# A change to a kernel

A Trainium2 kernel in raw Bass. Each change is traced through the code before it is run; then its result is given, and at the end why.

## The inputs

The reference program's inputs, by name, type and shape:

~~~text
x: float32 [3125, 256]
src: int32 [53125]
dst: int32 [53125]
edge_weight1: float32 [53125, 1]
node_vec1: float32 [3125, 1]
L0_gnn_att_w1: float32 [513, 256]
L0_gnn_att_b1: float32 [256]
L0_gnn_att_w2: float32 [256, 1]
L0_gnn_att_b2: float32 [1]
L0_gnn_mlp_w1: float32 [256, 256]
L0_gnn_mlp_b1: float32 [256]
L0_gnn_mlp_w2: float32 [256, 256]
L0_gnn_mlp_b2: float32 [256]
~~~

## The kernel

This version passes the check below. Parts that the changes do not touch are left out, as marked.

~~~python
import concourse.bass as bass
from concourse import mybir
from contextlib import ExitStack
def hyperbolic_gnn_layer(nc, x, src, dst, dist, att_w1, att_b1, att_w2, att_b2,
                         mlp_w1, mlp_b1, mlp_w2, mlp_b2, out):
    fp32 = mybir.dt.float32
    bf16 = mybir.dt.bfloat16
    i32 = mybir.dt.int32
    ALU = mybir.AluOpType
    ACT = mybir.ActivationFunctionType
    AX = mybir.AxisListType
    N, D = x.shape
    E = src.shape[0]
    P = 128
    NP = 125
    NB = N // NP
    EC = E // NP
    PAIR = 2 * P
    TG = 16
    PG = TG // 2
    LAG = 12
    NPAIR = (E + NB * (PAIR - 1)) // PAIR
    NG = -(-NPAIR // PG)
    assert NB * NP == N and EC * NP == E and NG % 2 == 1
    NPAIR = NG * PG
    J = 2 * NPAIR
    EPS = 1e-7
    SELF_MAX = -1.0000001
    MAGIC = 12582912.0
    NQ = -(-NB // 4)
    CHAIN = 11
    CHAIN_A = 6
    SC = 19
    MOVED = 140
    HOT = 4
    assert MOVED % HOT == 0 and (EC - MOVED) % SC == 0
    SCATTERS = (EC - MOVED) // SC
    LOW = 64
    WORD = 4096
    assert N < WORD
    ROOT50 = 50.0 ** 0.5
    sorted_dram = nc.dram_tensor("sorted_edges", (P * J, 2), fp32).ap()
    node_dram = nc.dram_tensor("node_rows", (N, 2 * D), fp32).ap()
    ctx = ExitStack()
    with ctx:
        def sb(name, shape, dt=fp32):
            return ctx.enter_context(nc.sbuf_tensor(name, shape, dt))
        def pb(name, shape, dt=fp32):
            return ctx.enter_context(nc.psum_tensor(name, shape, dt))
        def sem(name):
            return ctx.enter_context(nc.semaphore(name))
        parts = [sb(f"node_part{k}", [P, NB, 2 * D], bf16) for k in range(3)]
        sums = sb("sums", [P, NB, D])
# ... lines 54 to 59 left out
        weighted = sb("weighted", [P, 2, 2, P])
# ... lines 61 to 63 left out
        square_out = sb("square_out", [P, 2, D], bf16)
# ... lines 65 to 69 left out
        before = sb("before", [P, P])
# ... lines 71 to 76 left out
        bucket_of = sb("bucket_of", [1, NPAIR + 1], i32)
# ... lines 78 to 84 left out
        small = sb("small", [P, 24, NB])
        counts = sb("counts", [P, NB])
        off = sb("off", [P, 5, NB])
        stats = sb("stats", [P, 2, 6])
        meanvar = sb("meanvar", [P, NB, 2])
        sort = sums[:, :, :].rearrange("p b d -> p (b d)")
        def col(k):
            return sort[0:NP, k * EC:(k + 1) * EC]
        src_i = col(0).bitcast(i32)
        dst_i = col(1).bitcast(i32)
        dist_in = col(2)
        src_f, buck, local, pos, ind, scan, tmp = (col(k) for k in range(3, 10))
        pos_i, lo_i, hi_i, row_i = (col(k).bitcast(i32) for k in (0, 7, 8, 0))
        ones_row = col(14)
        rec_src = sort[0:NP, 10 * EC:12 * EC].rearrange("p (t c) -> p t c", c=2)
        slot_f, tile_f = src_f, tmp
        word_parts = (col(12), col(14), col(13))
        dst_f = col(13)
        dist_terms = (col(4), col(5), col(6))
        rough = col(7).bitcast(bf16)[:, 0:EC]
        flat_recs = recs[:, :, :].rearrange("p j c -> p (j c)")
# ... lines 106 to 112 left out
        xin = tangents[0:NP, :, :, :].rearrange("p a t d -> p (a t) d")[:, 0:NB, :]
# ... lines 114 to 124 left out
        pair_iota = sb("pair_iota", [1, NPAIR])
        pair_acc = sb("pair_acc", [1, NPAIR])
        slot_idx = sb("slot_idx", [P, 2, SC], i32)
        slot_rec = sb("slot_rec", [P, 2, SC, 2])
        def quad_buffers(k):
            flat = parts[k][:, :, :].rearrange("p b d -> p (b d)").bitcast(fp32)
            return [flat[:, i * 1024:(i + 1) * 1024].rearrange("p (c n) -> p c n", c=2) for i in range(2)]
# ... lines 132 to 134 left out
        def quad(q):
            return range(4 * q, min(NB, 4 * q + 4))
        h_ps, z_ps, turn_ps, agg_ps = ([pb(f"{name}_ps{k}", [P, 2 * D]) for k in range(2)]
                                       for name in ("h", "z", "turn", "agg"))
        at_ps = [t[:, 0:P].bitcast(bf16) for t in turn_ps]
        def two(bank):
            return bank[:, :].rearrange("p (k d) -> p k d", k=2)
        s = {}
        for name in (
                "edges_in", "weights_in", "x_in", "mlp_in",
                "consts_ready", "pool_step", "pool_turn", "defaults", "w1_zeroed", "w1c_split", "tails_zero", "table_tails",
                "fill_out", "vec", "counted", "count_ps", "sort_done", "slot_filled",
                "scattered0", "scattered1", "recs_in", "tile_iota",
                "terms_ready", "hots_built", "hots_scaled", "hots_used", "recs_ready", "base_done",
                "var_ready", "std_ready", "h_ready", "sq_setup", "theta_ready", "root_ready",
                "log_arg", "log_ready", "coef_ready", "ht_ps", "ht_sb", "pq_ps", "pf_ready",
                "part0", "rest_ready", "part1", "part2", "q_ready", "h_out", "q_out",
                "buckets_ready", "idx_ready", *(f"gath{j}" for j in range(PG)), "onehots", "at_ready",
                "at_copied", "expanded", "silu_done", "neg_done", "mink_done", "xy_done",
                "u_ready", "sq_done", "dot_done", "w_vec", "w_act", "weighted_ready",
                "agg_summed", "agg_added", "h_back", "x_back", "tail_agg", "self_u", "self_sq",
# ... lines 156 to 158 left out
        def wait(eng, name, value):
            if not (isinstance(value, int) and value <= 0):
                eng.wait_ge(s[name], value)
        block = ctx.enter_context(nc.Block())
        def groups(eng, body):
            for g in range(3):
                body((0, g))
            with eng.Fori(1, (NG - 1) // 2) as i:
                body((i, 1))
                body((i, 2))
        def at(g, per, plus):
            i, o = g
            return per * o + plus if isinstance(i, int) else i * (2 * per) + (per * o + plus)
        def pair(g, j, n):
            return (g[0], g[1] + (j + n) // PG), (j + n) % PG
        def there(g):
            return not (isinstance(g[0], int) and g[1] < 0)
        def pairs_left(per_pair):
            for n in range(LAG):
                per_pair(*pair((0, NG - 1), PG - LAG, n))
        @block.sync
        def _(sp):
            for a, d in ((src, src_i), (dst, dst_i), (dist, dist_in)):
                sp.dma_start(d, a.rearrange("(p t) -> p t", p=NP)).then_inc(s["edges_in"], 16)
            sp.dma_start(xin, x.rearrange("(b l) d -> l b d", l=NP)).then_inc(s["x_in"], 16)
            for half in range(2):
                sp.dma_start(w1[:, :, half * D:(half + 1) * D],
                             att_w1[half * D:(half + 1) * D, :].rearrange("(c p) d -> p c d", p=P)) \
                    .then_inc(s["weights_in"], 16)
            for a, d in ((att_w1[2 * D:2 * D + 1, :], w1c), (att_b1[None, :], b1row),
                         (att_w2.rearrange("d o -> o d"), w2row), (mlp_b2[None, :], mb2row)):
                sp.dma_start(d[:, :], a.broadcast_to((P, D))).then_inc(s["weights_in"], 16)
            for c in range(2):
                sp.dma_start(mb1col[:, c:c + 1], mlp_b1[c * P:(c + 1) * P][:, None]).then_inc(s["weights_in"], 16)
            sp.dma_start(b2col[:, :], att_b2[None, :].broadcast_to((P, 1))).then_inc(s["weights_in"], 16)
            sp.wait_ge(s["defaults"], 1)
            sp.dma_start(sorted_dram.rearrange("(p j) c -> p (j c)", p=P),
                         flat_recs[:, 0:2 * J]).then_inc(s["fill_out"], 16)
            sp.wait_ge(s["tails_zero"], 1)
            sp.wait_ge(s["w1c_split"], 1)
            for k in range(3):
                sp.dma_start(parts[k][NP:P, :, D:2 * D],
                             w1c_parts[NP:P, k, None, :].broadcast_to((P - NP, NB, D))).then_inc(s["table_tails"], 16)
            rows = node_dram.rearrange("(b l) d -> l b d", l=NP)
            sp.wait_ge(s["h_ready"], 1)
            sp.dma_start(rows[:, :, 0:D], h).then_inc(s["h_out"], 16)
            sp.wait_ge(s["q_ready"], NB)
            sp.dma_start(rows[:, :, D:2 * D], xin).then_inc(s["q_out"], 16)
            sp.wait_ge(s["scattered0"], 16 * SC * ((SCATTERS + 1) // 2))
            sp.wait_ge(s["scattered1"], 16 * SC * (SCATTERS // 2))
            sp.wait_ge(s["hots_built"], 4 * MOVED)
            sp.wait_ge(s["hots_scaled"], 4 * MOVED)
            sp.dma_start(raw.rearrange("p j c -> p (j c)"),
                         sorted_dram.rearrange("(p j) c -> p (j c)", p=P)).then_inc(s["recs_in"], 16)
            sp.wait_ge(s["expanded"], NPAIR)
            sp.wait_ge(s["u_ready"], J)
            sp.dma_start(h, rows[:, :, 0:D]).then_inc(s["h_back"], 16)
            for a, d in ((mlp_w1, mw1), (mlp_w2, mw2)):
                sp.dma_start(d, a.rearrange("(c p) d -> p c d", p=P)).then_inc(s["mlp_in"], 16)
            sp.wait_ge(s["agg_summed"], NPAIR)
            sp.wait_ge(s["sq_done"], J)
            sp.dma_start(xin, x.rearrange("(b l) d -> l b d", l=NP)).then_inc(s["x_back"], 16)
            sp.wait_ge(s["out_ready"], 1)
            sp.dma_start(out.rearrange("(b l) d -> l b d", l=NP), xin).then_inc(s["out_done"], 16)
            sp.wait_ge(s["out_done"], 16)
        @block.gpsimd
        def _(pool):
            n = [0]
            def step(ins):
                n[0] += 1
                ins.then_inc(s["pool_step"], 1)
                pool.wait_ge(s["pool_step"], n[0])
            g = nc.gpsimd
            step(g.memset(recs[:, :, :], 0.0))
            pool.nop().then_inc(s["defaults"], 1)
            step(g.memset(ones[:, :], 1.0))
            step(g.affine_select(out=ident[:, :], in_=ones[:, :], compare_op=ALU.is_equal, fill=0.0, base=0,
# ... lines 236 to 241 left out
            step(g.iota(iota_f[:, :], pattern=[[1, P]], base=0, channel_multiplier=0,
                        allow_small_or_imprecise_dtypes=True))
            step(g.tensor_copy(iota_b[:, :], iota_f[:, :]))
            pool.nop().then_inc(s["consts_ready"], 1)
            pool.wait_ge(s["weights_in"], 16 * 9)
            g.memset(w1[0:1, 0, :], 0.0).then_inc(s["w1_zeroed"], 1)
            for k in range(3):
                step(g.memset(parts[k][96:P, :, :], 0.0))
            pool.nop().then_inc(s["tails_zero"], 1)
            pool.wait_ge(s["sort_done"], 1)
            pool.wait_ge(s["fill_out"], 16)
            g.iota(tile_iota, pattern=[[1, J]], base=0, channel_multiplier=0,
                   allow_small_or_imprecise_dtypes=True).then_inc(s["tile_iota"], 1)
            def scatter(i, slot, first_use, count):
                base = i * (2 * SC) + slot * SC
                if not first_use:
                    pool.wait_ge(s[f"scattered{slot}"], count * (16 * SC))
                g.tensor_copy(slot_idx[0:NP, slot, :], row_i[:, bass.ds(base, SC)]).then_inc(s["slot_filled"], 1)
                g.tensor_copy(slot_rec[0:NP, slot, :, :], rec_src[:, bass.ds(base, SC), :]).then_inc(s["slot_filled"], 1)
                pool.wait_ge(s["slot_filled"], i * 4 + 2 * slot + 2)
                pool.nop().then_inc(s["pool_turn"], 1)
                for c in range(SC):
                    g.indirect_dma_start(sorted_dram,
                                         bass.IndirectOffsetOnAxis(ap=slot_idx[0:NP, slot, c:c + 1], axis=0),
                                         slot_rec[0:NP, slot, c, :], None).then_inc(s[f"scattered{slot}"], 16)
# ... lines 267 to 280 left out
            def gather(gr):
                for j in range(PG):
                    wait(pool, "expanded", at(gr, PG, j + 1 - PG))
                    wait(pool, "u_ready", at(gr, TG, 2 * j + 2 - TG))
                    g.tensor_copy(idx_now[:, j, :], dst_of[:, bass.ds(at(gr, TG, 2 * j), 2)]) \
                        .then_inc(s["idx_ready"], 1)
                    pool.wait_ge(s["idx_ready"], at(gr, PG, j + 1))
                    pool.nop().then_inc(s["pool_turn"], 1)
                    for k in range(2):
                        g.indirect_dma_start(gathered[:, j, k, :], None, node_dram,
                                             bass.IndirectOffsetOnAxis(ap=idx_now[:, j, k:k + 1], axis=0)) \
                            .then_inc(s[f"gath{j}"], 16)
            groups(pool, gather)
        @block.tensor
        def _(pe):
            t = nc.tensor
            pe.wait_ge(s["consts_ready"], 1)
            pe.wait_ge(s["counted"], 1)
            t.matmul(agg_ps[0][0:NP, 0:NB], before[0:NP, 0:NP], counts[0:NP, :], start=True, stop=True)
            t.matmul(agg_ps[1][:, 0:NB], ones[0:NP, :], counts[0:NP, :], start=True, stop=True).then_inc(s["count_ps"], 1)
            pe.wait_ge(s["weights_in"], 16 * 9)
            pe.wait_ge(s["h_ready"], 1)
            pe.wait_ge(s["w1_zeroed"], 1)
            def turn(b):
                wait(pe, "ht_sb", b - 1)
                for c in range(2):
                    last = t.transpose(turn_ps[b % 2][:, c * NP:(c + 1) * NP], h[:, b, c * P:(c + 1) * P],
                                       ident[0:NP, 0:NP])
                last.then_inc(s["ht_ps"], 1)
            def move_column(c, slot, first=False, last=False):
                pe.wait_ge(s["hots_built"], c * 4 + 4)
                pe.wait_ge(s["hots_scaled"], c * 4 + 4)
                for k in range(6):
                    ins = t.matmul(agg_ps[k // 3][:, 0:J], slot_val[0:NP, slot, k, :], tile_hot[0:NP, slot, :],
                                   start=(first and k % 3 == 0), stop=(last and k % 3 == 2))
                ins.then_inc(s["hots_used"], 1)
            turn(0)
            for b in range(NB):
# ... lines 319 to 332 left out
                    move_column(i * HOT + slot, slot)
            for slot in range(HOT):
                move_column(MOVED - HOT + slot, slot, last=(slot == HOT - 1))
            bucket = [t.alloc_register(f"pe_bucket{j}") for j in range(2)]
            pe.wait_ge(s["buckets_ready"], 1)
            pe.wait_ge(s["part2"], NB)
            pe.wait_ge(s["table_tails"], 48)
            pe.wait_ge(s["sq_setup"], NB)
            def turn_onehots(gr, j):
                slot, ring = j % 2, (gr[1] % 2) * TG + 2 * j
                wait(pe, "onehots", at(gr, 3 * PG, 3 * j + 3))
                wait(pe, "at_copied", at(gr, PG, j - 1))
                for k in range(2):
                    last = t.transpose(at_ps[slot][:, k * P:(k + 1) * P], onehot[:, ring + k, :], ident_b[:, :])
                last.then_inc(s["at_ready"], 1)
            def load_bucket(gr, j):
                t.reg_load(bucket[j % 2], bucket_of[0:1, bass.ds(at(gr, PG, j), 1)])
# ... lines 350 to 365 left out
            def add_up(gr, j):
                if not there(gr):
                    return
                slot, par = j % 2, gr[1] % 2
                wait(pe, "weighted_ready", at(gr, TG, 2 * j + 2))
                wait(pe, "agg_added", at(gr, PG, j + 1))
                for k in range(2):
                    last = t.matmul(agg_ps[slot][0:NP, 0:D], weighted[:, slot, k, 0:NP],
                                    tangents[:, par, 2 * j + k, :], start=(k == 0), stop=(k == 1))
                last.then_inc(s["agg_summed"], 1)
            def pe_group(gr):
                for j in range(PG):
                    expand(gr, j)
                    turn_onehots(*pair(gr, j, 2))
                    load_bucket(*pair(gr, j, 1))
                    add_up(*pair(gr, j, -LAG))
# ... lines 382 to 388 left out
            def turn_sums(q):
                wait(pe, "t_sb", 2 * q)
                for c in range(2):
                    for n, b in enumerate(quad(q)):
                        last = t.transpose(turn_ps[c][:, n * NP:(n + 1) * NP], sums[0:NP, b, c * P:(c + 1) * P],
                                           ident[0:NP, 0:NP])
                last.then_inc(s["t_ps"], 1)
# ... lines 396 to 411 left out
                        last = t.matmul(agg_ps[b % 2][0:NP, 0:D], hidT[q % 2][:, f, n * NP:(n + 1) * NP],
                                        mw2[:, f, :], start=(f == 0), stop=(f == 1))
                    last.then_inc(s["m2_ps"], 1)
        @block.scalar
        def _(act):
            a = nc.scalar
            act.wait_ge(s["var_ready"], 1)
            a.activation(small[0:NP, 1, :], small[0:NP, 0, :], ACT.Sqrt).then_inc(s["std_ready"], 1)
            act.wait_ge(s["h_ready"], 1)
            act.wait_ge(s["base_done"], 1)
            for b in range(NB):
                wait(act, "sq_setup", b - 1)
                a.activation(square_out[0:NP, b % 2, 0:D - 1], h[:, b, 1:D], ACT.Square,
                             accum_out=small[0:NP, 2, b:b + 1]).then_inc(s["sq_setup"], 1)
            act.wait_ge(s["theta_ready"], 1)
            act.wait_ge(s["sq_setup"], NB)
            a.activation(small[0:NP, 6, :], small[0:NP, 5, :], ACT.Sqrt).then_inc(s["root_ready"], 1)
            a.activation(small[0:NP, 7, :], small[0:NP, 2, :], ACT.Sqrt).then_inc(s["root_ready"], 1)
            act.wait_ge(s["log_arg"], 1)
            a.activation(small[0:NP, 9, :], small[0:NP, 8, :], ACT.Ln).then_inc(s["log_ready"], 1)
            act.wait_ge(s["coef_ready"], 1)
            act.wait_ge(s["tails_zero"], 1)
            def scale_column(c, slot, first_use=False):
                if not first_use:
                    act.wait_ge(s["hots_used"], c + (1 - HOT))
                act.wait_ge(s["hots_built"], c * 4 + 1)
                for k in range(2, 6):
                    part = (*word_parts, *dist_terms)[k]
                    a.activation(slot_val[0:NP, slot, k, :], slot_hot[0:NP, slot, :], ACT.Copy,
                                 scale=part[:, bass.ds(c + (EC - MOVED), 1)]).then_inc(s["hots_scaled"], 1)
            def copy_turn(b):
                act.wait_ge(s["ht_ps"], b + 1)
                wait(act, "pq_ps", b - 1)
                a.activation(hT[:, b % 2, 0:2 * NP], turn_ps[b % 2][:, 0:2 * NP], ACT.Copy).then_inc(s["ht_sb"], 1)
            def second_part(b):
                act.wait_ge(s["rest_ready"], 2 * b + 2)
                a.activation(parts[1][0:NP, b, :].rearrange("p (a d) -> p a d", a=2), rest[0:NP, :, :], ACT.Copy) \
                    .then_inc(s["part1"], 1)
# ... lines 450 to 469 left out
            def copy_turned(gr, j):
                slot = j % 2
                wait(act, "at_ready", at(gr, PG, j + 1))
                wait(act, "expanded", at(gr, PG, j - 1))
                a.activation(onehot_t[:, slot, :, :].rearrange("p k e -> p (k e)"), at_ps[slot], ACT.Copy) \
                    .then_inc(s["at_copied"], 1)
            def hidden_layer(gr, j):
                slot = j % 2
                wait(act, "expanded", at(gr, PG, j + 1))
                wait(act, "dot_done", at(gr, TG, 2 * j - 2))
                a.activation(hidden[:, slot, :, :], two(z_ps[slot]), ACT.Silu) \
                    .then_inc(s["silu_done"], 1)
            def square_tangents(gr, j):
                if not there(gr):
                    return
                par = gr[1] % 2
                for k in range(2):
                    wait(act, "u_ready", at(gr, TG, 2 * j + k + 1))
                    wait(act, "sq_done", at(gr, TG, 2 * j + k - 1))
                    a.activation(square_out[:, k, 0:D - 1], tangents[:, par, 2 * j + k, 1:D], ACT.Square,
                                 accum_out=uu[:, par, 2 * j + k:2 * j + k + 1]).then_inc(s["sq_done"], 1)
# ... lines 491 to 507 left out
            def weigh_onehots(gr, j):
                if not there(gr):
                    return
                slot, par = j % 2, gr[1] % 2
                wait(act, "w_vec", at(gr, CHAIN, CHAIN))
                wait(act, "agg_summed", at(gr, PG, j - 1))
                for k in range(2):
                    a.activation(weighted[:, slot, k, 0:NP], onehot[:, par * TG + 2 * j + k, 0:NP], ACT.Copy,
                                 scale=weight[:, par, 2 * j + k:2 * j + k + 1]).then_inc(s["weighted_ready"], 1)
            def act_group(gr):
                for j in range(PG):
                    weigh_onehots(*pair(gr, j, -LAG))
                    hidden_layer(gr, j)
                    copy_turned(*pair(gr, j, 2))
                    square_tangents(*pair(gr, j, -1))
                    if j == 2:
                        roots((gr[0], gr[1] - 1))
# ... lines 525 to 536 left out
            def say(o, i, f, scale=1.0):
                n_said[0] += 1
                act.wait_ge(s["tail_ask"], n_said[0])
                a.activation(small[0:NP, o, :], small[0:NP, i, :], f, scale=scale).then_inc(s["tail_say"], 1)
# ... lines 541 to 563 left out
            for b in range(NB):
                act.wait_ge(s["y_ready"], b + 1)
                act.wait_ge(s["y_sq"], b) if b else None
                a.activation(square_out[0:NP, 1, 0:D - 1], sums[0:NP, b, 1:D], ACT.Square,
                             accum_out=small[0:NP, 13, b:b + 1]).then_inc(s["y_sq"], 1)
            say(15, 14, ACT.Sqrt)
        @block.vector
        def _(dve):
            v = nc.vector
            n = [0]
            def step(ins):
                n[0] += 1
                ins.then_inc(s["vec"], 1)
                dve.wait_ge(s["vec"], n[0])
            def sm(k, rows=NP):
                return small[0:rows, k, :]
            dve.wait_ge(s["edges_in"], 48)
            step(v.tensor_copy(src_f, src_i))
            step(v.tensor_scalar(buck, src_f, 1.0 / NP, 0.5 / NP - 0.5, ALU.mult, ALU.add))
            step(v.tensor_scalar(buck, buck, MAGIC, None, ALU.add))
            step(v.tensor_scalar(buck, buck, -MAGIC, None, ALU.add))
            step(v.scalar_tensor_tensor(local, buck, -float(NP), src_f, ALU.mult, ALU.add))
            for b in range(NB):
                step(v.tensor_scalar(ind, buck, float(b), None, ALU.is_equal, ALU.add,
                                     accum_out=counts[0:NP, b:b + 1]))
            dve.nop().then_inc(s["counted"], 1)
            step(v.memset(ones_row, 1.0))
            step(v.tensor_copy(dst_f, dst_i))
            step(v.tensor_scalar(word_parts[0], local, float(WORD), float(WORD), ALU.mult, ALU.add))
            step(v.tensor_tensor(rec_src[:, :, 0], word_parts[0], dst_f, ALU.add))
            step(v.tensor_copy(rec_src[:, :, 1], dist_in))
            dve.wait_ge(s["consts_ready"], 1)
            dve.wait_ge(s["count_ps"], 1)
            step(v.tensor_scalar(off[:, 0, :], agg_ps[1][:, 0:NB], 1.0 / PAIR, (PAIR - 1.0) / PAIR - 0.498,
# ... lines 598 to 600 left out
            step(v.tensor_tensor_scan(off[:, 1, :], ones[:, 0:NB], off[:, 0, :], 0.0, ALU.mult, ALU.add))
            step(v.tensor_tensor(off[:, 2, :], off[:, 1, :], off[:, 0, :], ALU.subtract))
            step(v.scalar_tensor_tensor(off[0:NP, 3, :], off[0:NP, 2, :], float(PAIR), agg_ps[0][0:NP, 0:NB],
                                        ALU.mult, ALU.add))
            step(v.tensor_scalar(off[0:NP, 4, :], off[0:NP, 3, :], -1.0, None, ALU.add))
            dve.nop().then_inc(s["base_done"], 1)
            for b in range(NB):
                step(v.tensor_scalar(ind, buck, float(b), None, ALU.is_equal))
                step(v.tensor_tensor_scan(scan, ones_row, ind, off[0:NP, 4, b:b + 1], ALU.mult, ALU.add))
                if b == 0:
                    step(v.tensor_tensor(pos, ind, scan, ALU.mult))
                else:
                    step(v.tensor_tensor(tmp, ind, scan, ALU.mult))
                    step(v.tensor_tensor(pos, pos, tmp, ALU.add))
            step(v.tensor_copy(pos_i, pos))
            step(v.tensor_scalar(lo_i, pos_i, P - 1, None, ALU.bitwise_and))
            step(v.tensor_scalar(hi_i, pos_i, P.bit_length() - 1, None, ALU.logical_shift_right))
            step(v.tensor_copy(src_f, lo_i))
            step(v.tensor_copy(tmp, hi_i))
            step(v.scalar_tensor_tensor(pos, src_f, float(J), tmp, ALU.mult, ALU.add))
            step(v.tensor_copy(row_i, pos))
            dve.nop().then_inc(s["sort_done"], 1)
            step(v.memset(pair_acc[:, :], 0.0))
            for b in range(NB - 1):
                step(v.scalar_tensor_tensor(pair_acc[:, :], pair_iota[:, :], off[0:1, 1, b:b + 1], pair_acc[:, :],
                                            ALU.is_ge, ALU.add))
            step(v.tensor_copy(bucket_of[:, 0:NPAIR], pair_acc[:, :]))
            step(v.memset(bucket_of[:, NPAIR:NPAIR + 1], 0))
            dve.nop().then_inc(s["buckets_ready"], 1)
            dve.wait_ge(s["weights_in"], 16 * 9)
            step(v.tensor_scalar(nb2col[:, :], b2col[:, :], -1.0, None, ALU.mult))
            step(v.tensor_copy(w1c_parts[:, 0, :], w1c[:, :]))
            step(v.tensor_tensor(w1c[:, :], w1c[:, :], w1c_parts[:, 0, :], ALU.subtract))
            step(v.tensor_copy(w1c_parts[:, 1, :], w1c[:, :]))
            step(v.tensor_tensor(w1c_parts[:, 2, :], w1c[:, :], w1c_parts[:, 1, :], ALU.subtract))
            dve.nop().then_inc(s["w1c_split"], 1)
            dve.wait_ge(s["x_in"], 16)
            for b in range(NB):
                step(v.bn_stats(stats[0:NP, b % 2, :], xin[:, b, :]))
                step(v.bn_aggr(meanvar[0:NP, b, :], stats[0:NP, b % 2, :]))
            step(v.tensor_scalar(sm(0), meanvar[0:NP, :, 1], 1e-5, None, ALU.add))
            dve.nop().then_inc(s["var_ready"], 1)
            dve.wait_ge(s["std_ready"], 1)
            step(v.reciprocal(sm(3), sm(1)))
            for b in range(NB):
                step(v.tensor_scalar(h[:, b, :], xin[:, b, :], meanvar[0:NP, b, 0:1], small[0:NP, 3, b:b + 1],
                                     ALU.subtract, ALU.mult))
            step(v.tensor_scalar(h, h, 0.0, None, ALU.max))
            dve.nop().then_inc(s["h_ready"], 1)
            step(v.tensor_scalar(sm(3), h[:, :, 0], 1.0 + EPS, None, ALU.max))
            step(v.tensor_scalar(sm(4), sm(3), -1.0, None, ALU.add))
            step(v.scalar_tensor_tensor(sm(5), sm(3), 1.0, sm(4), ALU.add, ALU.mult))
            dve.nop().then_inc(s["theta_ready"], 1)
            dve.wait_ge(s["root_ready"], 2)
            step(v.tensor_tensor(sm(8), sm(6), sm(3), ALU.add))
            dve.nop().then_inc(s["log_arg"], 1)
            step(v.tensor_scalar(sm(7), sm(7), 1e-15, None, ALU.max))
            step(v.reciprocal(sm(10), sm(7)))
            dve.wait_ge(s["log_ready"], 1)
            step(v.tensor_tensor(sm(11), sm(9), sm(10), ALU.mult))
            dve.nop().then_inc(s["coef_ready"], 1)
            step(v.tensor_tensor(sm(12), h[:, :, 0], h[:, :, 0], ALU.mult))
            step(v.tensor_tensor(sm(12), sm(2), sm(12), ALU.subtract))
# ... lines 664 to 676 left out
            def build_column(c, slot, first_use=False):
                here = bass.ds(c + (EC - MOVED), 1)
                if not first_use:
                    dve.wait_ge(s["hots_used"], c + (1 - HOT))
                v.tensor_scalar(slot_hot[0:NP, slot, :], iota_b[0:NP, :], slot_f[:, here], None,
                                ALU.is_equal).then_inc(s["hots_built"], 1)
                v.tensor_scalar(tile_hot[0:NP, slot, :], tile_iota[0:NP, :], tile_f[:, here], None,
                                ALU.is_equal).then_inc(s["hots_built"], 1)
                for k in range(2):
                    v.tensor_scalar(slot_val[0:NP, slot, k, :], iota_b[0:NP, :], slot_f[:, here],
                                    word_parts[k][:, here], ALU.is_equal, ALU.mult).then_inc(s["hots_built"], 1)
            dve.wait_ge(s["tails_zero"], 1)
            dve.wait_ge(s["table_tails"], 48)
            def third_part(b):
                dve.wait_ge(s["part1"], b + 1)
                v.tensor_tensor(parts[2][0:NP, b, :].rearrange("p (a d) -> p a d", a=2), rest[0:NP, :, :],
                                parts[1][0:NP, b, :].rearrange("p (a d) -> p a d", a=2),
                                ALU.subtract).then_inc(s["part2"], 1)
            for b in range(NB):
                if b:
# ... lines 697 to 703 left out
                    .then_inc(s["rest_ready"], 1)
                dve.wait_ge(s["part0"], 2 * b + 2)
                v.tensor_tensor(rest[0:NP, 1, :], pf[0:NP, b % 2, :], parts[0][0:NP, b, D:2 * D], ALU.subtract) \
                    .then_inc(s["rest_ready"], 1)
            third_part(NB - 1)
            dve.wait_ge(s["part2"], NB)
            for slot in range(HOT):
                build_column(slot, slot, first_use=True)
            with dve.Fori(1, MOVED // HOT) as i:
                for slot in range(HOT):
                    build_column(i * HOT + slot, slot)
            dve.wait_ge(s["recs_in"], 16)
            dve.wait_ge(s["hots_used"], MOVED)
            step(v.tensor_tensor(word, raw[:, :, 0], agg_ps[0][:, 0:J], ALU.add))
            step(v.tensor_copy(word_i, word))
            step(v.tensor_scalar(recs[:, 0:J, 1].bitcast(i32), word_i, WORD - 1, None, ALU.bitwise_and))
            step(v.tensor_scalar(high_i, word_i, WORD.bit_length() - 1, None, ALU.logical_shift_right))
            step(v.tensor_copy(recs[:, 0:J, 0], high_i))
            step(v.memset(recs[:, J:, :], 0.0))
            dve.nop().then_inc(s["recs_ready"], 1)
            step(v.tensor_scalar(recs[:, :, 0], recs[:, :, 0], -1.0, None, ALU.add))
            step(v.tensor_tensor(recs[:, 0:J, 2], raw[:, :, 1], agg_ps[1][:, 0:J], ALU.add))
# ... lines 726 to 729 left out
            step(v.tensor_tensor(dist_parts[:, :, 2], rest_d, dist_parts[:, :, 1], ALU.subtract))
            dve.nop().then_inc(s["agg_added"], 1)
            dve.nop().then_inc(s["agg_added"], 1)
            bucket = [v.alloc_register(f"dve_bucket{j}") for j in range(2)]
            def build_onehot(gr, j, k):
                ring = (gr[1] % 2) * TG + 2 * j
                wait(dve, "weighted_ready", at(gr, TG, 2 * j + 2 - 2 * TG))
                v.tensor_scalar(onehot[:, ring + k, 0:NP], iota_b[:, 0:NP],
                                recs[:, bass.ds(at(gr, TG, 2 * j + k), 1), 0], None,
                                ALU.is_equal).then_inc(s["onehots"], 1)
            def build_distance(gr, j):
                ring = (gr[1] % 2) * TG + 2 * j
                v.tensor_copy(onehot[:, ring:ring + 2, NP:P], dist_parts[:, bass.ds(at(gr, TG, 2 * j), 2), :]) \
                    .then_inc(s["onehots"], 1)
            def attention_dot(gr, j, k):
                if not there(gr):
                    return
                slot, par = j % 2, gr[1] % 2
                wait(dve, "silu_done", at(gr, PG, j + 1))
                wait(dve, "dot_done", at(gr, TG, 2 * j + k - 1))
                v.tensor_tensor_reduce(out=dot_out[:, k, :], in0=hidden[:, slot, k, :], in1=w2row[:, :],
                                       scale=1.0, scalar=0.0, op0=ALU.mult, op1=ALU.add,
                                       accum_out=logit[:, par, 2 * j + k:2 * j + k + 1]) \
                    .then_inc(s["dot_done"], 1)
            def load_bucket(gr, j):
                if there(gr):
                    v.reg_load(bucket[j % 2], bucket_of[0:1, bass.ds(at(gr, PG, j), 1)])
            def add_sums(gr, j):
                if not there(gr):
                    return
                b = v.snap(bucket[j % 2])
                wait(dve, "agg_summed", at(gr, PG, j + 1))
                wait(dve, "agg_added", at(gr, PG, j + 2))
                v.tensor_tensor(sums[0:NP, bass.ds(b, 1), :], agg_ps[j % 2][0:NP, None, 0:D],
                                sums[0:NP, bass.ds(b, 1), :], ALU.add).then_inc(s["agg_added"], 1)
# ... lines 765 to 790 left out
            def chain(gr, n, ins):
                ins.then_inc(s["w_vec"], 1)
                wait(dve, "w_vec", at(gr, CHAIN, n))
# ... lines 794 to 821 left out
            def vec_group(gr):
                for j in range(PG):
                    vec_pair(gr, j)
                    add_sums(*pair(gr, j, -LAG - 1))
                    load_bucket(*pair(gr, j, -LAG))
                    if j < 4:
                        to_weights((gr[0], gr[1] - 1), j)
# ... lines 829 to 838 left out
            def last_sums(gr, j):
                load_bucket(gr, j)
                add_sums(gr, j)
# ... lines 842 to 858 left out
            def ask():
                asked[0] += 1
                dve.nop().then_inc(s["tail_ask"], 1)
                dve.wait_ge(s["tail_say"], asked[0])
# ... lines 863 to 927 left out
_INS = ["x", "src", "dst", "edge_weight1", "L0_gnn_att_w1", "L0_gnn_att_b1", "L0_gnn_att_w2", "L0_gnn_att_b2",
        "L0_gnn_mlp_w1", "L0_gnn_mlp_b1", "L0_gnn_mlp_w2", "L0_gnn_mlp_b2"]
def kernel(**inputs):
# ... lines 931 to 936 left out
    for name in _INS:
# ... lines 938 to 941 left out
        args.append(nc.dram_tensor(f"in_{name}_dram", a.shape, _mybir.dt.from_np(a.dtype), kind="ExternalInput").ap())
    shape = inputs["x"].shape
    args.append(nc.dram_tensor("out_0_dram", shape, _mybir.dt.from_np(_np.dtype("float32")),
# ... lines 945 to 949 left out
~~~

## The check

Each version is built for the chip and then run in the instruction-level simulator with its race detector on. The run must end, and the outputs must be finite and agree with the reference within bounds. A version can fail by a data race, a semaphore race, a deadlock, NaN or inf, wrong values, a read of memory that it has not written, or a refusal by the build. The simulator fills memory that was never written with NaN and refuses most reads of bytes that still belong to an earlier tile.

## Change 1, to the kernel above

~~~diff
--- before.py
+++ after.py
@@ -93,7 +93,10 @@
         src_i = col(0).bitcast(i32)
         dst_i = col(1).bitcast(i32)
         dist_in = col(2)
-        src_f, buck, local, pos, ind, scan, tmp = (col(k) for k in range(3, 10))
+        src_f, buck, local, pos = (col(k) for k in range(3, 7))
+        tmp = col(9)
+        scans, picks = (col(7), col(8)), (col(9), col(0))
+        inds = [parts[0][0:NP, :, :].rearrange("p b d -> p (b d)")[:, b * EC:(b + 1) * EC] for b in range(NB)]
         pos_i, lo_i, hi_i, row_i = (col(k).bitcast(i32) for k in (0, 7, 8, 0))
         ones_row = col(14)
         rec_src = sort[0:NP, 10 * EC:12 * EC].rearrange("p (t c) -> p t c", c=2)
@@ -142,11 +145,11 @@
         s = {}
         for name in (
                 "edges_in", "weights_in", "x_in", "mlp_in",
-                "consts_ready", "pool_step", "pool_turn", "defaults", "w1_zeroed", "w1c_split", "tails_zero", "table_tails",
+                "consts_ready", "pool_step", "pool_turn", "defaults", "w1_zeroed", "w1c_split", "table_tails",
                 "fill_out", "vec", "counted", "count_ps", "sort_done", "slot_filled",
                 "scattered0", "scattered1", "recs_in", "tile_iota",
                 "terms_ready", "hots_built", "hots_scaled", "hots_used", "recs_ready", "base_done",
-                "var_ready", "std_ready", "h_ready", "sq_setup", "theta_ready", "root_ready",
+                "x_summed", "x_squared", "x_centred", "var_ready", "std_ready", "rstd_ready", "h_ready", "sq_setup", "theta_ready", "root_ready",
                 "log_arg", "log_ready", "coef_ready", "ht_ps", "ht_sb", "pq_ps", "pf_ready",
                 "part0", "rest_ready", "part1", "part2", "q_ready", "h_out", "q_out",
                 "buckets_ready", "idx_ready", *(f"gath{j}" for j in range(PG)), "onehots", "at_ready",
@@ -194,13 +197,16 @@
             sp.wait_ge(s["defaults"], 1)
             sp.dma_start(sorted_dram.rearrange("(p j) c -> p (j c)", p=P),
                          flat_recs[:, 0:2 * J]).then_inc(s["fill_out"], 16)
-            sp.wait_ge(s["tails_zero"], 1)
+            for k in range(3):
+                sp.dma_start(parts[k][NP:P, :, 0:D],
+                             flat_recs[NP:P, None, J * 3:J * 3 + D // 2].bitcast(bf16).broadcast_to((P - NP, NB, D))) \
+                    .then_inc(s["table_tails"], 16)
             sp.wait_ge(s["w1c_split"], 1)
             for k in range(3):
                 sp.dma_start(parts[k][NP:P, :, D:2 * D],
                              w1c_parts[NP:P, k, None, :].broadcast_to((P - NP, NB, D))).then_inc(s["table_tails"], 16)
             rows = node_dram.rearrange("(b l) d -> l b d", l=NP)
-            sp.wait_ge(s["h_ready"], 1)
+            sp.wait_ge(s["h_ready"], NB)
             sp.dma_start(rows[:, :, 0:D], h).then_inc(s["h_out"], 16)
             sp.wait_ge(s["q_ready"], NB)
             sp.dma_start(rows[:, :, D:2 * D], xin).then_inc(s["q_out"], 16)
@@ -245,11 +251,9 @@
             pool.nop().then_inc(s["consts_ready"], 1)
             pool.wait_ge(s["weights_in"], 16 * 9)
             g.memset(w1[0:1, 0, :], 0.0).then_inc(s["w1_zeroed"], 1)
-            for k in range(3):
-                step(g.memset(parts[k][96:P, :, :], 0.0))
-            pool.nop().then_inc(s["tails_zero"], 1)
             pool.wait_ge(s["sort_done"], 1)
             pool.wait_ge(s["fill_out"], 16)
+            pool.wait_ge(s["table_tails"], 48)
             g.iota(tile_iota, pattern=[[1, J]], base=0, channel_multiplier=0,
                    allow_small_or_imprecise_dtypes=True).then_inc(s["tile_iota"], 1)
             def scatter(i, slot, first_use, count):
@@ -299,7 +303,7 @@
             t.matmul(agg_ps[0][0:NP, 0:NB], before[0:NP, 0:NP], counts[0:NP, :], start=True, stop=True)
             t.matmul(agg_ps[1][:, 0:NB], ones[0:NP, :], counts[0:NP, :], start=True, stop=True).then_inc(s["count_ps"], 1)
             pe.wait_ge(s["weights_in"], 16 * 9)
-            pe.wait_ge(s["h_ready"], 1)
+            pe.wait_ge(s["h_ready"], NB)
             pe.wait_ge(s["w1_zeroed"], 1)
             def turn(b):
                 wait(pe, "ht_sb", b - 1)
@@ -336,7 +340,7 @@
             bucket = [t.alloc_register(f"pe_bucket{j}") for j in range(2)]
             pe.wait_ge(s["buckets_ready"], 1)
             pe.wait_ge(s["part2"], NB)
-            pe.wait_ge(s["table_tails"], 48)
+            pe.wait_ge(s["table_tails"], 96)
             pe.wait_ge(s["sq_setup"], NB)
             def turn_onehots(gr, j):
                 slot, ring = j % 2, (gr[1] % 2) * TG + 2 * j
@@ -415,11 +419,32 @@
         @block.scalar
         def _(act):
             a = nc.scalar
+            act.wait_ge(s["x_in"], 16)
+            for b in range(NB):
+                wait(act, "x_summed", b - 1)
+                a.activation(square_out[0:NP, b % 2, :], xin[:, b, :], ACT.Copy,
+                             accum_out=small[0:NP, 13, b:b + 1]).then_inc(s["x_summed"], 1)
+            act.wait_ge(s["x_summed"], NB)
+            a.activation(small[0:NP, 14, :], small[0:NP, 13, :], ACT.Copy, scale=-1.0 / D) \
+                .then_inc(s["x_summed"], 1)
+            act.wait_ge(s["x_summed"], NB + 1)
+            for b in range(NB):
+                wait(act, "x_squared", b - 1)
+                a.activation(square_out[0:NP, b % 2, :], xin[:, b, :], ACT.Square, bias=small[0:NP, 14, b:b + 1],
+                             accum_out=small[0:NP, 0, b:b + 1]).then_inc(s["x_squared"], 1)
             act.wait_ge(s["var_ready"], 1)
             a.activation(small[0:NP, 1, :], small[0:NP, 0, :], ACT.Sqrt).then_inc(s["std_ready"], 1)
-            act.wait_ge(s["h_ready"], 1)
-            act.wait_ge(s["base_done"], 1)
-            for b in range(NB):
+            for b in range(NB):
+                wait(act, "x_squared", NB if b == 0 else 0)
+                a.activation(xin[:, b, :], xin[:, b, :], ACT.Identity, bias=small[0:NP, 14, b:b + 1]) \
+                    .then_inc(s["x_centred"], 1)
+            act.wait_ge(s["rstd_ready"], 1)
+            for b in range(NB):
+                act.wait_ge(s["x_centred"], b + 1)
+                a.activation(h[:, b, :], xin[:, b, :], ACT.Relu, scale=small[0:NP, 3, b:b + 1]) \
+                    .then_inc(s["h_ready"], 1)
+            for b in range(NB):
+                act.wait_ge(s["h_ready"], b + 1)
                 wait(act, "sq_setup", b - 1)
                 a.activation(square_out[0:NP, b % 2, 0:D - 1], h[:, b, 1:D], ACT.Square,
                              accum_out=small[0:NP, 2, b:b + 1]).then_inc(s["sq_setup"], 1)
@@ -430,7 +455,7 @@
             act.wait_ge(s["log_arg"], 1)
             a.activation(small[0:NP, 9, :], small[0:NP, 8, :], ACT.Ln).then_inc(s["log_ready"], 1)
             act.wait_ge(s["coef_ready"], 1)
-            act.wait_ge(s["tails_zero"], 1)
+            act.wait_ge(s["sort_done"], 1)
             def scale_column(c, slot, first_use=False):
                 if not first_use:
                     act.wait_ge(s["hots_used"], c + (1 - HOT))
@@ -575,6 +600,10 @@
                 n[0] += 1
                 ins.then_inc(s["vec"], 1)
                 dve.wait_ge(s["vec"], n[0])
+            def mark(ins):
+                n[0] += 1
+                ins.then_inc(s["vec"], 1)
+                return n[0]
             def sm(k, rows=NP):
                 return small[0:rows, k, :]
             dve.wait_ge(s["edges_in"], 48)
@@ -584,8 +613,9 @@
             step(v.tensor_scalar(buck, buck, -MAGIC, None, ALU.add))
             step(v.scalar_tensor_tensor(local, buck, -float(NP), src_f, ALU.mult, ALU.add))
             for b in range(NB):
-                step(v.tensor_scalar(ind, buck, float(b), None, ALU.is_equal, ALU.add,
+                mark(v.tensor_scalar(inds[b], buck, float(b), None, ALU.is_equal, ALU.add,
                                      accum_out=counts[0:NP, b:b + 1]))
+            dve.wait_ge(s["vec"], n[0])
             dve.nop().then_inc(s["counted"], 1)
             step(v.memset(ones_row, 1.0))
             step(v.tensor_copy(dst_f, dst_i))
@@ -604,14 +634,26 @@
                                         ALU.mult, ALU.add))
             step(v.tensor_scalar(off[0:NP, 4, :], off[0:NP, 3, :], -1.0, None, ALU.add))
             dve.nop().then_inc(s["base_done"], 1)
-            for b in range(NB):
-                step(v.tensor_scalar(ind, buck, float(b), None, ALU.is_equal))
-                step(v.tensor_tensor_scan(scan, ones_row, ind, off[0:NP, 4, b:b + 1], ALU.mult, ALU.add))
-                if b == 0:
-                    step(v.tensor_tensor(pos, ind, scan, ALU.mult))
-                else:
-                    step(v.tensor_tensor(tmp, ind, scan, ALU.mult))
-                    step(v.tensor_tensor(pos, pos, tmp, ALU.add))
+            def rank(b):
+                return mark(v.tensor_tensor_scan(scans[b % 2], ones_row, inds[b], off[0:NP, 4, b:b + 1],
+                                                 ALU.mult, ALU.add))
+            ranked, picked = rank(0), 0
+            for b in range(NB + 1):
+                ranks, ranked = ranked, rank(b + 1) if b + 1 < NB else 0
+                if b:
+                    dve.wait_ge(s["vec"], picked)
+                if b > 1:
+                    mark(v.tensor_tensor(pos, pos, picks[(b - 1) % 2], ALU.add))
+                if b < NB:
+                    dve.wait_ge(s["vec"], ranks)
+                    picked = mark(v.tensor_tensor(pos if b == 0 else picks[b % 2], inds[b], scans[b % 2], ALU.mult))
+                if b == NB - 8:
+                    dve.wait_ge(s["x_squared"], NB)
+                    v.tensor_scalar(sm(0), sm(0), 1.0 / D, 1e-5, ALU.mult, ALU.add).then_inc(s["var_ready"], 1)
+                if b == NB - 4:
+                    dve.wait_ge(s["std_ready"], 1)
+                    v.reciprocal(sm(3), sm(1)).then_inc(s["rstd_ready"], 1)
+            dve.wait_ge(s["vec"], n[0])
             step(v.tensor_copy(pos_i, pos))
             step(v.tensor_scalar(lo_i, pos_i, P - 1, None, ALU.bitwise_and))
             step(v.tensor_scalar(hi_i, pos_i, P.bit_length() - 1, None, ALU.logical_shift_right))
@@ -620,13 +662,6 @@
             step(v.scalar_tensor_tensor(pos, src_f, float(J), tmp, ALU.mult, ALU.add))
             step(v.tensor_copy(row_i, pos))
             dve.nop().then_inc(s["sort_done"], 1)
-            step(v.memset(pair_acc[:, :], 0.0))
-            for b in range(NB - 1):
-                step(v.scalar_tensor_tensor(pair_acc[:, :], pair_iota[:, :], off[0:1, 1, b:b + 1], pair_acc[:, :],
-                                            ALU.is_ge, ALU.add))
-            step(v.tensor_copy(bucket_of[:, 0:NPAIR], pair_acc[:, :]))
-            step(v.memset(bucket_of[:, NPAIR:NPAIR + 1], 0))
-            dve.nop().then_inc(s["buckets_ready"], 1)
             dve.wait_ge(s["weights_in"], 16 * 9)
             step(v.tensor_scalar(nb2col[:, :], b2col[:, :], -1.0, None, ALU.mult))
             step(v.tensor_copy(w1c_parts[:, 0, :], w1c[:, :]))
@@ -634,19 +669,7 @@
             step(v.tensor_copy(w1c_parts[:, 1, :], w1c[:, :]))
             step(v.tensor_tensor(w1c_parts[:, 2, :], w1c[:, :], w1c_parts[:, 1, :], ALU.subtract))
             dve.nop().then_inc(s["w1c_split"], 1)
-            dve.wait_ge(s["x_in"], 16)
-            for b in range(NB):
-                step(v.bn_stats(stats[0:NP, b % 2, :], xin[:, b, :]))
-                step(v.bn_aggr(meanvar[0:NP, b, :], stats[0:NP, b % 2, :]))
-            step(v.tensor_scalar(sm(0), meanvar[0:NP, :, 1], 1e-5, None, ALU.add))
-            dve.nop().then_inc(s["var_ready"], 1)
-            dve.wait_ge(s["std_ready"], 1)
-            step(v.reciprocal(sm(3), sm(1)))
-            for b in range(NB):
-                step(v.tensor_scalar(h[:, b, :], xin[:, b, :], meanvar[0:NP, b, 0:1], small[0:NP, 3, b:b + 1],
-                                     ALU.subtract, ALU.mult))
-            step(v.tensor_scalar(h, h, 0.0, None, ALU.max))
-            dve.nop().then_inc(s["h_ready"], 1)
+            dve.wait_ge(s["h_ready"], NB)
             step(v.tensor_scalar(sm(3), h[:, :, 0], 1.0 + EPS, None, ALU.max))
             step(v.tensor_scalar(sm(4), sm(3), -1.0, None, ALU.add))
             step(v.scalar_tensor_tensor(sm(5), sm(3), 1.0, sm(4), ALU.add, ALU.mult))
@@ -685,8 +708,6 @@
                 for k in range(2):
                     v.tensor_scalar(slot_val[0:NP, slot, k, :], iota_b[0:NP, :], slot_f[:, here],
                                     word_parts[k][:, here], ALU.is_equal, ALU.mult).then_inc(s["hots_built"], 1)
-            dve.wait_ge(s["tails_zero"], 1)
-            dve.wait_ge(s["table_tails"], 48)
             def third_part(b):
                 dve.wait_ge(s["part1"], b + 1)
                 v.tensor_tensor(parts[2][0:NP, b, :].rearrange("p (a d) -> p a d", a=2), rest[0:NP, :, :],
@@ -707,11 +728,19 @@
                     .then_inc(s["rest_ready"], 1)
             third_part(NB - 1)
             dve.wait_ge(s["part2"], NB)
+            dve.wait_ge(s["table_tails"], 96)
             for slot in range(HOT):
                 build_column(slot, slot, first_use=True)
             with dve.Fori(1, MOVED // HOT) as i:
                 for slot in range(HOT):
                     build_column(i * HOT + slot, slot)
+            step(v.memset(pair_acc[:, :], 0.0))
+            for b in range(NB - 1):
+                step(v.scalar_tensor_tensor(pair_acc[:, :], pair_iota[:, :], off[0:1, 1, b:b + 1], pair_acc[:, :],
+                                            ALU.is_ge, ALU.add))
+            step(v.tensor_copy(bucket_of[:, 0:NPAIR], pair_acc[:, :]))
+            step(v.memset(bucket_of[:, NPAIR:NPAIR + 1], 0))
+            dve.nop().then_inc(s["buckets_ready"], 1)
             dve.wait_ge(s["recs_in"], 16)
             dve.wait_ge(s["hots_used"], MOVED)
             step(v.tensor_tensor(word, raw[:, :, 0], agg_ps[0][:, 0:J], ALU.add))
~~~

### Trace

1. Hunks in order.
 - Names: `ind` and `scan` become `inds` (bf16 slices of `parts[0][0:NP]`), `scans` (cols 7, 8) and `picks` (cols 9, 0).
 - Semaphores: `tails_zero` goes; `x_summed`, `x_squared`, `x_centred`, `rstd_ready` come.
 - SP: three zero-tail DMAs from `flat_recs` into `parts[k][NP:P, :, 0:D]`, on `table_tails`; `h_ready` becomes NB.
 - Pool: the memsets of the tails go; a wait `table_tails` 48 is added before the iota.
 - PE: `h_ready` NB, `table_tails` 96.
 - ACT: the layer norm moves here; `base_done` goes; `tails_zero` becomes `sort_done`.
 - DVE: `mark`, unwaited counting, a pipelined rank loop, bn_stats removed, `pair_acc` moved after the columns, the tail wait moved and raised to 96.

2. `inds`. Slice b covers columns b*EC to (b+1)*EC of NB*2D. `sort` holds 15*EC columns in NB*D. The assert gives N < 4096, so NB is at most 32; D is 256 by `two` and the c loops. Hence EC <= 32*256/15 = 546, which does not by itself prove EC <= 512. EC = 140 + 19n, and lower NB gives smaller EC; only NB of 31 or 32 could exceed the space. The values 0 and 1 are exact in bf16, and `counts` stays fp32. Nothing here shows a fault.

3. Does something overwrite `parts[0]` while `inds` is still read? The tail DMAs write partitions 125 to 127, while `inds` uses 0 to 124. The writer of `part0` is in left-out lines. The ACT code near `second_part` follows `act.wait_ge(s["coef_ready"], 1)`, and DVE marks that after `sort_done`, hence after every rank. A DVE writer would follow in program order. The printed lines show no early writer.

4. Rank loop by hand. Before it, rank(0) writes `scans[0]`. At b=0, rank(1) writes `scans[1]`, the wait covers rank(0), and pick 0 writes `pos`. At b=1, rank(2) rewrites `scans[0]` without a wait after pick 0 read it; then `picked` is awaited, rank(1) is awaited, and pick 1 fills `picks[1]`. At b=2, pick 1 is awaited, `pos += picks[1]`, and pick 2 fills `picks[0]`. At b=3 the add reads `picks[0]`; the wait for pick 2 also covers the add before it, since the `vec` increments are from one queue. At b=NB, `ranked` is 0, the last pick is awaited and added. Every read-after-write has a wait. The rewrites after reads rely on DVE order alone in `scans`: the Trainium skill gives VectorE a strict FIFO whose next op starts after the pipe empties, and its stale-data warning concerns read-after-write. This order is therefore supported for a write following a read, though the race detector's view of it is not printed.

5. Columns: col 0 (`picks[1]`) was `src_i`, already consumed, and becomes `row_i` only after the final `vec` wait. Cols 7 and 8 become `lo_i` and `hi_i` after the same wait. No overlap with `ones_row` (14), `buck` (4) or `pos` (6).

6. ACT norm. `act.wait_ge(s["x_in"], 16)` precedes the sums. Slot b%2 of `square_out` is reused after `x_summed` b-1, so b=2 waits for 1. The mean goes to `small[14]` as -sum/D after `x_summed` NB, and NB+1 is awaited before its use as bias. `x_squared` NB gates DVE's `sum/D + 1e-5`; `var_ready` gates Sqrt, `std_ready` gates the reciprocal, `rstd_ready` gates Relu. Centring in place waits for `x_squared` NB and each Relu for `x_centred` b+1. The population variance equals bn_aggr's, and Relu after a positive scale equals the old max. Scale and bias as [P,1] pointers are legal on ScalarE.

7. Deadlock? ACT needs only `x_in` up to `x_squared`. DVE reaches b = NB-8 after `count_ps`, which PE produces before it waits for `h_ready`. DVE later waits for `h_ready` NB, which needs `rstd_ready`, already sent. `buckets_ready` moves after the columns; PE waits for it only after its last `move_column`. No cycle. The removed `base_done` wait is implied by `rstd_ready`, which DVE sends later.

8. Zero source: `flat_recs[NP:P, None, J*3:J*3 + D // 2]` is 128 fp32 words read as 256 bf16. Pool's memset clears all of `recs` before `defaults`, which SP awaits. The declared length of `recs` and the aliases near it are left out, so its bound cannot be summed here.

9. Semaphore `table_tails`. SP issues three zero DMAs, each `then_inc(s["table_tails"], 16)`. It then runs only `sp.wait_ge(s["w1c_split"], 1)` and issues three w1c DMAs with the same increment. The total is 96. The waits of PE and DVE at 96 need all six. Pool's new wait is `pool.wait_ge(s["table_tails"], 48)`: which three must it mean?

10. Can other increments fill that 48? The question is whether DMAs 1 to 3 have landed before DMA 4 can be issued. SP never waits for `table_tails` between the batches. `w1c_split` comes from DVE after `weights_in`, `sort_done` and five steps; none of those waits for a tail DMA, and DVE's own tail wait now lies far later, before `build_column`. Pool's position does not hold SP back either. So all six may be in flight together. `fill_out` is another semaphore and orders none of the six.

11. Count it. Each destination spans three partitions, so a divisor of 3 gives k = 3 at most: the Trainium skill says an HWDGE sequencer posts the remaining 16-k at once and that two DMAs sharing one semaphore can satisfy a wait with the wrong completions. With k = 3, six issued DMAs give 6*13 = 78 >= 48 before any data lands. With only the first three issued the wait is exact; once the fourth is issued it is not. Completion is not FIFO per issuing engine, so one SP queue does not restore the order.

12. What hangs on it: the wait stands before the iota into `tile_iota`, whose bytes are declared in left-out lines; it may overwrite the zero source. Even without that, a wait of 48 met by a mix of six unordered increments is itself ambiguous. The old code had three DMAs and waited for 48, the full total; the new count splits the total without separating the batches.

13. Other partial waits, for comparison: `weights_in` counts 2+4+2+1 = 9 DMAs and is awaited at 144; `edges_in` 48 is all three; `scattered` is split in two semaphores and each refill awaits the full count. `h_ready` at b+1 is one engine's ordered increments. Only `table_tails` 48 is a partial wait over concurrent DMAs.

14. Weighing: arithmetic, columns and deadlock close. The write-after-read in step 4 is a smaller risk, and the bound in step 8 is unseen. The certain flaw in the ordering is Pool's 48 against 96 from two unordered batches. The forecast is a semaphore race reported at that wait, with a pass possible only if the detector treats the SP queue's DMAs as ordered.

Verdict before the run: it fails with a semaphore race (chance of passing: 13 in 100).

### Result

The version failed with a data race.

~~~text
RaceCondition: Single-core race (core 0)
WRITE(sums) without proper synchronization with prior op READ(sums) which is DVE instruction #45, but this WRITE is only synchronized with DVE instructions through #43.
Prior Instruction I-6567 : DVE TensorTensor wait:S[vec]>=43 out=[dt.float32@sums_set+2550:[[6400, 125], [1, 425]]] in=[dt.bfloat16@node_part0_set:[[12800, 125], [1, 425]], dt.float32@sums_set+2975:[[6400, 125], [1, 425]]] op=AluOpType.mult  update:S[vec]++1
Current Instruction I-6568 : DVE TensorScalarPtr out=[dt.float32@sums_set+2975:[[6400, 125], [1, 425]]] in=[dt.float32@sums_set+5950:[[6400, 125], [1, 425]], dt.float32@off_set+102:[[125, 125], [1, 1]], dt.bfloat16@node_part0_set+850:[[12800, 125], [1, 425]]] op0=AluOpType.mult reverse0=False op1=AluOpType.add reverse1=False apply_transpose=False is_tensor_scalar_addr=False is_scalar_tensor_tensor=True is_tensor_tensor_scan=True negate_second_output=False  update:S[vec]++1
~~~

## Trying a fix

With 425 columns per `col`, `sums_set+2975` is column 7, `scans[0]`. The prior instruction is pick 0, `pos = inds[0] * scans[0]`, DVE instruction #45, itself waiting for 43. The current one is rank(2), which overwrites `scans[0]` with only 43, rank(0), awaited. The line `ranks, ranked = ranked, rank(b + 1) ...` issues rank(2) at b=1 before `dve.wait_ge(s["vec"], picked)`. Step 4 saw this missing wait but accepted queue order in its place. Every later rank repeats the slip. A repair can await pick b-1 before rank(b+1); moving the existing wait up needs no third buffer. Separately, Pool's `table_tails` 48 can be filled by any of six unordered DMAs, as steps 9 to 11 found, so it must await all 96.

~~~diff
--- before.py
+++ after.py
@@ -254,5 +254,5 @@
             pool.wait_ge(s["sort_done"], 1)
             pool.wait_ge(s["fill_out"], 16)
-            pool.wait_ge(s["table_tails"], 48)
+            pool.wait_ge(s["table_tails"], 96)
             g.iota(tile_iota, pattern=[[1, J]], base=0, channel_multiplier=0,
                    allow_small_or_imprecise_dtypes=True).then_inc(s["tile_iota"], 1)
@@ -640,7 +640,7 @@
             ranked, picked = rank(0), 0
             for b in range(NB + 1):
-                ranks, ranked = ranked, rank(b + 1) if b + 1 < NB else 0
                 if b:
                     dve.wait_ge(s["vec"], picked)
+                ranks, ranked = ranked, rank(b + 1) if b + 1 < NB else 0
                 if b > 1:
                     mark(v.tensor_tensor(pos, pos, picks[(b - 1) % 2], ALU.add))
~~~

Each rank now follows the awaited pick that last read its scan buffer. That same wait covers the earlier add, so reuse of `picks` and `pos` stays ordered, and no count changes. Pool's 96 cannot close a cycle: SP's second batch needs only `w1c_split`, which DVE sends without Pool's later work. The remaining risk is a fault hidden behind the first, most likely an alias of `h` or the zero source in left-out lines. Chance of passing: 77 in 100.

The patched version passed the check.

The run confirms that with the existing wait moved above `rank(b + 1)` the two scan buffers pass the check; the patched version was not run on a chip. The patch cures the fault and gives up issuing rank(b+1) before pick b-1 is awaited. No run tested the Pool hunk alone. Its 96 ends the ambiguity but also awaits the three w1c DMAs, more than the iota needs if it guards only the zero source. So "it must await all 96" was too strict: 48 would also be exact if SP waited for 48 before it issued the second batch, or if that batch had its own semaphore.

## Why change 1 failed

The rule, from the message, is that this checker wants proper synchronization (here a semaphore wait) covering the earlier reader of the same bytes before a VectorE op overwrites them, even when the reader is on VectorE too. Before the change every op of this loop went through `step`, which waits on `vec` after each one; `mark` does not.

The chip case is not settled. The stale data that the Trainium skill reports on VectorE is from reads after writes, and it adds that an op not held starts before the pipe empties. The run shows only what the checker accepts.

The trace in hindsight. Step 4 found the exact pair: "At b=1, rank(2) rewrites `scans[0]` without a wait after pick 0 read it". It rightly said of `scans` "The rewrites after reads rely on DVE order alone" and that the detector's view is not printed, but it then called that order "supported", citing the pipe drain without its caveat that an unheld op starts earlier.

Step 14 therefore ranked the pair too low. It is met on every schedule, before Pool's tail wait, which follows `sort_done`.

Steps 9 to 12 named a second fault: 48 awaited on a semaphore that six DMAs raise. That hazard is real: with k = 3, four issued DMAs post 4*13 = 52 at once, before any data lands. The failing run stopped without reporting it, and no run tested it alone. The patched version does not have it: Pool waits for all 96.

To carry over. When per-op waits become batched waits in a software pipeline on one engine, check for each buffer rewrite that a semaphore wait covering its last reader, or an explicit drain, precedes it; this checker does not accept queue order for a write after a read on VectorE.
